# A change to a kernel

A Trainium2 kernel in raw Bass. Each change is traced through the code before it is run; then its result is given, and at the end why.

## The inputs

The reference program's inputs, by name, type and shape:

~~~text
x: float32 [8, 512, 256]
itok_B_0_8: int32 [8]
condB_tauraws: float32 [8]
cond_256: float32 [8, 64]
condB_bn2: float32 [8]
cond_1024: float32 [8, 256]
L0_cond_W1: float32 [10, 256, 64]
L0_cond_b1: float32 [10, 64]
L0_cond_W2: float32 [10, 64, 256]
L0_cond_b2: float32 [10, 256]
L0_cond_gamma: float32 [10, 256]
L0_cond_beta: float32 [10, 256]
L0_ffn_Wg: float32 [8, 256]
L0_ffn_W1: float32 [8, 256, 1024]
L0_ffn_b1: float32 [8, 1024]
L0_ffn_W2: float32 [8, 1024, 256]
L0_ffn_b2: float32 [8, 256]
L1_cond_tau_ctx: float32 []
L1_cond_Wg: float32 [256, 512]
L1_cond_bg: float32 [256]
L1_cond_Wn1: float32 [64, 256]
L1_cond_bn1: float32 [64]
L1_cond_Wsoma: float32 [256, 256]
L1_cond_bsoma: float32 [256]
L1_cond_Wtemp: float32 [256, 256]
L1_cond_btemp: float32 [256]
L1_cond_Wout: float32 [256, 256]
L1_cond_gamma: float32 [256]
L1_cond_beta: float32 [256]
L1_ffn_router_w: float32 [64, 256]
L1_ffn_w_gate: float32 [64, 256, 192]
L1_ffn_w_up: float32 [64, 256, 192]
L1_ffn_w_down: float32 [64, 192, 256]
L1_ffn_ws_gate_up: float32 [256, 384]
L1_ffn_ws_down: float32 [192, 256]
~~~

## The kernel

This version passes the check below. Parts that the changes do not touch are left out, as marked.

~~~python
from contextlib import ExitStack
import concourse.bass as bass
from concourse import mybir
F32 = mybir.dt.float32
F32R = mybir.dt.float32r
BF16 = mybir.dt.bfloat16
I32 = mybir.dt.int32
U32 = mybir.dt.uint32
ALU = mybir.AluOpType
ACT = mybir.ActivationFunctionType
AX = mybir.AxisListType
P = 128
B, S, H = 8, 512, 256
TOK = B * S
CT = H // P
# ... lines 16 to 20 left out
HD = D // 2
DRIVES, TRACES = 3, 3
HN = H // 4
E1, TOPK, CAP, FF1 = 64, 8, 128, 192
# ... lines 25 to 30 stand in the diff
def level(m, per=1):
    return (m + 1 + CREDIT) * per
def wait_moved(eng, sem, m, per):
    if not isinstance(m, int) or m >= 0:
        eng.wait_ge(sem, (m + 1) * per)
def settle(eng, tally):
    eng.sem_inc(tally, 1)
def build(nc, t):
    ctx = ExitStack()
    credited = []
    def sb(name, shape, dt=F32):
        return ctx.enter_context(nc.sbuf_tensor(name, shape, dt))
    def sem(name, per=1):
        s = ctx.enter_context(nc.semaphore(name))
        if per:
            credited.append((s, per))
        return s
    out = t["out"]
    x_rows = t["x"].rearrange("b s h -> (b s) h")
    n0_rows = nc.dram_tensor("n0_rows", (TOK, H), F32, kind="Internal").ap()
# ... lines 51 to 53 left out
    z_rows = nc.dram_tensor("z_rows", (TOK + P, ZW), F32, kind="Internal").ap()
    with ctx:
        ident = sb("ident", [P, P])
# ... lines 57 to 61 left out
        before = sb("before", [NT, NT], BF16)
# ... lines 63 to 67 left out
        gam0 = sb("gam0", [P, B, CT])
        bet0 = sb("bet0", [P, B, CT])
# ... lines 70 to 76 left out
        router = sb("router", [P, CT, E1])
# ... lines 78 to 92 left out
        mask_all = sb("mask_all", [P, E1, NT], BF16)
# ... lines 94 to 97 left out
        def sb(name, shape, dt=F32):
            return ctx_of[0].enter_context(nc.sbuf_tensor(name, shape, dt))
# ... lines 100 to 104 left out
        idxT = sb("idxT", [P, B, E0], I32)
# ... lines 106 to 134 left out
        xg0 = [sb(f"xg0_{p}", [P, 4, H]) for p in range(2)]
        ex_raw = sb("ex_raw", [P, CT, S])
        ex_hi = [sb(f"ex_hi{p}", [P, CT, S], F32R) for p in range(2)]
        ex_lo = [sb(f"ex_lo{p}", [P, CT, S], F32R) for p in range(2)]
# ... lines 139 to 167 left out
        zrow = sb("zrow", [P, TT, ZW])
        zT = sb("zT", [P, CT, S])
        top8 = sb("top8", [P, TT, 8])
        rep = sb("rep", [P, TT, E1])
        neg = sb("neg", [P, TT, E1])
        mask = sb("mask", [P, TT, E1])
        ex = sb("ex", [P, TT, E1])
# ... lines 175 to 187 left out
        meta = sb("meta", [P, 4, 3])
        cb = sb("cb", [P, 4])
        cmp = sb("cmp", [P, 4, P])
        pos = sb("pos", [P, 4])
# ... lines 192 to 198 stand in the diff
                 for i in range(RING)]
        wex = [w[:, 0:CT * 2 * FF1 + H] for w in wring]
        wdb = [w[:, CT * 2 * FF1 + H:WW] for w in wring]
        sg1 = [sb(f"sg1_{p}", [P, FF1]) for p in range(2)]
# ... lines 203 to 205 left out
        share = [sb(f"share{i}", [P, 1]) for i in range(4)]
        bank = ctx.enter_context(nc.psum_tensor("bank", [P, 8, 512], F32))
        def two(n):
            return bank[:, n:n + 2, :]
        def rows4(n):
            return bank[:, n:n + 2, :].rearrange("p k (j c) -> p (k j) c", c=H)
        decay = bank[:, 7, 0:D + 1]
        def h1_bank(n):
# ... lines 214 to 219 stand in the diff
        LAST = slice(P - FR, P)
        assert FR == P - FR
        loaded0 = sem("loaded0", 0)
        loaded1 = sem("loaded1", 0)
        x1_set = sem("x1_set", 0)
        z_dummy = sem("z_dummy", 0)
        zeros_set = sem("zeros_set", 0)
        ident_set = sem("ident_set", 0)
        consts = sem("consts", 0)
        tally = sem("tally", 0)
        prep1 = sem("prep1", 0)
        prep1a = sem("prep1a", 0)
        N_CONST0 = 2
        a_x = [sem(f"a_x{p}", 16) for p in range(2)]
        a_in = [sem(f"a_in{p}", 16 * 6) for p in range(2)]
        a_stored = [sem(f"a_stored{p}", 16) for p in range(2)]
        a_xTm, a_xT, a_hm, a_h, a_ad, a_y, a_mv, a_rstd, a_nrm, a_nT, a_yT, a_lgm, a_lg = (
            sem("a_" + n) for n in ("xTm", "xT", "hm", "h", "ad", "y", "mv", "rstd", "nrm", "nT", "yT", "lgm", "lg"))
        credits = [len(credited)]
        k_sub, k_exp, k_prob, k_pT, k_sel, k_idx, k_lists, k_rev, k_tab = (
            sem("k_" + n, 0) for n in ("sub", "exp", "prob", "pT", "sel", "idx", "lists", "rev", "tab"))
        b_w1, b_w2 = sem("b_w1", 16), sem("b_w2", 32)
# ... lines 242 to 247 stand in the diff
            sem("b_" + n) for n in ("T", "exT", "hm", "h", "o", "oa", "out"))
        credits.append(len(credited))
        c_m8, c_t8, c_mod, c_gb, c_scan, c_add = (sem("c_" + n) for n in ("m8", "t8", "mod", "gb", "scan", "add"))
        c_no = sem("c_no", TT)
        c_mst = sem("c_mst", 16)
        c_mdl = [sem(f"c_mdl{n}", 16) for n in range(2)]
        c_pad, e_pad = sem("c_pad", 0), sem("e_pad", 0)
        c_in = [sem(f"c_in{p}", 16) for p in range(2)]
        c_xr, c_zst, c_ost = sem("c_xr", 16), sem("c_zst", 16), sem("c_ost", 16)
        (c_Tm, c_x1T, c_ctx, c_wgm, c_wgt, c_gat, c_h1m, c_h1, c_som, c_so, c_u,
         c_tem, c_gt, c_pr, c_om, c_mv, c_rs, c_zm, c_zT, c_lgm, c_neg, c_ex, c_top, c_zr,
         c_bm, c_bt, c_hsB, c_am, c_at, c_hsA, c_dm, c_fin) = (
            sem("c_" + n) for n in (
                "Tm", "x1T", "ctx", "wgm", "wgt", "gat", "h1m", "h1", "som", "so", "u",
                "tem", "gt", "pr", "om", "mv", "rs", "zm", "zT", "lgm", "neg", "ex", "top", "zr",
# ... lines 263 to 269 stand in the diff
            sem("e_" + n) for n in ("ms", "R", "Rc", "B", "S", "G", "slot", "T", "xT", "gu", "sg", "h", "hT", "hc", "d", "ys"))
        block = ctx.enter_context(nc.Block())
        def grant(eng, lo, hi):
            for s, per in credited[lo:hi]:
                eng.sem_inc(s, CREDIT * per)
# ... lines 275 to 290 left out
        def _(sp):
            def a_load(b):
# ... lines 293 to 296 left out
                sp.dma_start(w1c[p][:, :, :], t["aW1"].rearrange("l (c p) a -> l p c a", p=P)[bass.ds(lang, 1), :, :, :].rearrange("l p c a -> (l p) c a")).then_inc(a_in[p], 16)
                sp.dma_start(w2c[p][0:AD, :], t["aW2"][bass.ds(lang, 1), :, :].rearrange("l a c -> (l a) c")).then_inc(a_in[p], 16)
                sp.dma_start(w2c[p][AD:AD + 1, :], t["ab2"][bass.ds(lang, 1), :]).then_inc(a_in[p], 16)
                sp.dma_start(b1c[p][:, :], t["ab1"][bass.ds(lang, 1), :].rearrange("l a -> a l")).then_inc(a_in[p], 16)
                sp.dma_start(gam0[:, b, :], t["agam"][bass.ds(lang, 1), :, :].rearrange("l p c -> (l p) c")).then_inc(a_in[p], 16)
                sp.dma_start(bet0[:, b, :], t["abet"][bass.ds(lang, 1), :, :].rearrange("l p c -> (l p) c")).then_inc(a_in[p], 16)
            for b in range(B):
                a_load(b)
            def b_load(g, last):
                for q in range(2):
                    e = 2 * g + q
                    sp.wait_ge(b_w1l, level(e - 1))
                    sp.dma_start(w1s[:, :].rearrange("p (c f) -> p c f", c=CT), t["fW1"].rearrange("e (c p) f -> e p c f", p=P)[bass.ds(e, 1), :, :, :].rearrange("e p c f -> (e p) c f")).then_inc(b_w1, 16)
                    sp.wait_ge(b_w2l, level(e - 1))
                    sp.wait_ge(b_oa, level(2 * (e - 2) + 1))
                    sp.dma_start(w2s[:, :].rearrange("p (f c) -> p f c", c=H), t["fW2"].rearrange("e (f p) c -> e p f c", p=P)[bass.ds(e, 1), :, :, :].rearrange("e p f c -> (e p) f c")).then_inc(b_w2, 16)
                    sp.dma_start(b2r[q][:, :], t["fb2"][bass.ds(e, 1), :].to_broadcast([P, H])).then_inc(b_w2, 16)
# ... lines 314 to 370 left out
            for e in range(RING, E1):
# ... lines 372 to 374 left out
        def _(pool):
            G = nc.gpsimd
            G.memset(ident[:, :], 0.0)
            pool.drain()
            G.memset(hT[AD:AD + 1, :], 1.0)
            pool.drain()
            G.affine_select(out=ident[:, :], in_=ident[:, :], compare_op=ALU.not_equal, fill=1.0, base=0,
                            pattern=[[-1, P]], channel_multiplier=1)
            pool.drain().then_inc(ident_set, 1)
            G.memset(ws_db[0:P - FR, :], 0.0)
            pool.drain()
            G.memset(tri[:, :], 1.0)
            pool.drain()
            G.memset(before[:, :], 1.0)
            pool.drain()
            G.memset(mhalf[:, :], -0.5)
            pool.drain()
            G.iota(iota_f[:, :], [[1, P]], base=0, channel_multiplier=0, allow_small_or_imprecise_dtypes=True)
            pool.drain()
            G.iota(iota_p[:, :], [[0, 1]], base=0, channel_multiplier=1, allow_small_or_imprecise_dtypes=True)
            pool.drain()
            G.iota(dummy_row[:, :], [[0, 1]], base=TOK, channel_multiplier=1, allow_small_or_imprecise_dtypes=True)
            pool.drain()
            G.iota(rowbase[:, :], [[0, 1]], base=0, channel_multiplier=S // E0)
            pool.drain()
            G.memset(Rx[:, :, P + 2], 1.0)
            pool.drain()
            G.iota(Rx[:, :, P + 1], [[0, 4]], base=0, channel_multiplier=P, allow_small_or_imprecise_dtypes=True)
            pool.drain()
            G.memset(flip[:, :], 0.0)
            pool.drain()
            G.affine_select(out=flip[:, :], in_=flip[:, :], compare_op=ALU.not_equal, fill=1.0, base=1 - P,
# ... lines 407 to 409 left out
            G.affine_select(out=tri[:, :], in_=tri[:, :], compare_op=ALU.is_ge, fill=0.0, base=0,
                            pattern=[[1, P]], channel_multiplier=-1)
            pool.drain()
            G.affine_select(out=before[:, :], in_=before[:, :], compare_op=ALU.is_ge, fill=0.0, base=-1,
# ... lines 414 to 416 left out
            def a_pow(b):
# ... lines 418 to 420 left out
                G.tensor_scalar(veps[:, :], mv[p][:, :, 1], EPS, None, ALU.add)
                pool.drain()
                G.tensor_tensor(rstd[p][:, :], veps[:, :], mhalf[:, :], ALU.pow).then_inc(a_rstd, 1)
# ... lines 424 to 426 left out
            for first in (True, False):
# ... lines 428 to 430 left out
                G.tensor_tensor(lo[0][:, :], src[:, :], hi[0][:, :].bitcast(F32), ALU.subtract).then_inc(split, 1)
# ... lines 432 to 435 left out
            def b_gather(g, r):
                p, e, s = r & 1, 2 * g + (r >> 1), 4 * g + r
                pool.wait_ge(b_T, level(s - 2))
                settle(pool, tally)
                G.tensor_copy(take[p][:, :], idxT[:, 4 * p:4 * p + 4, bass.ds(e, 1)].rearrange("p b e -> p (b e)")).then_inc(b_take, 1)
                pool.wait_ge(b_take, level(s))
                settle(pool, tally)
# ... lines 443 to 448 stand in the diff
                wait_moved(pool, b_put[p], e - 1, 64)
                settle(pool, tally)
                G.tensor_copy(put[p][:, :], idxT[:, 4 * p:4 * p + 4, bass.ds(e, 1)].rearrange("p b e -> p (b e)")).then_inc(b_place, 1)
                pool.wait_ge(b_place, level(s))
                settle(pool, tally)
            def b_put_rows(r, j):
                p = r & 1
                G.indirect_dma_start(x1_rows[:, :], bass.IndirectOffsetOnAxis(ap=put[p][:, j:j + 1], axis=0),
                                     ob[p][:, j, :], None, compute_op=ALU.add).then_inc(b_put[p], 16)
# ... lines 458 to 461 left out
            def rstd_of(q):
                pool.wait_ge(c_mv, level(q))
                pool.wait_ge(c_no, level(q - 1, TT))
                G.tensor_scalar(veps1[:, :], mv1[:, :, 1], 4 * EPS, None, ALU.add)
                G.tensor_scalar(shift1[:, :], mv1[:, :, 0], -1.0, None, ALU.mult)
                pool.drain()
                G.tensor_tensor(rstd1[:, :], veps1[:, :], mhalf[:, :], ALU.pow)
                pool.drain()
                G.tensor_tensor(shift1[:, :], shift1[:, :], rstd1[:, :], ALU.mult).then_inc(c_rs, 1)
            def drive_of(b, d):
# ... lines 472 to 476 left out
                G.tensor_tensor(drive[n % DRIVES], gb[d % 2],
                                md[d // HD][:, d % HD, :].unsqueeze(1).to_broadcast([P, CT, S]), ALU.mult).then_inc(c_u, 1)
            def add_trace(b, d):
# ... lines 480 to 483 left out
                G.tensor_tensor(acc[b % 2][:, :, :], acc[b % 2][:, :, :], trace[((D - 1) * b + d - 1) % TRACES], ALU.add).then_inc(c_add, 1)
            def b_group(g, last):
                for r in range(4):
                    if r < 2:
                        b_gather(g, r + 2)
                    elif not last:
# ... lines 490 to 496 stand in the diff
                if on(b - 2):
                    rstd_of(b - 2)
                if on(b - 1):
                    drive_of(b - 1, 7)
# ... lines 501 to 526 left out
                if b == B:
                    pool.wait_ge(c_add, added(B - 1, D - 1))
                    for r in range(RING):
                        o = G.memset(wdb[r][0:P - FR, :], 0.0)
                    o.then_inc(e_pad, 1)
            def front_only():
# ... lines 533 to 538 left out
                drive_of(0, 2)
                b_put_rows(3, 3)
                G.memset(hsB[0:P - FR, :], 0.0).then_inc(c_pad, 1)
            conditioning(front_only, step)
# ... lines 543 to 551 stand in the diff
                pool.wait_ge(e_ys, level(e))
# ... lines 553 to 566 stand in the diff
                           odd_rows[0:TOK, :].rearrange("(a r) c -> a (r c)", a=P),
                           accum_op=ALU.add, max_dma_last_dim=8192).then_inc(e_sum, 16)
        @block.scalar
        def _(act):
# ... lines 571 to 582 left out
            def a_back(b):
                act.wait_ge(a_nT, level(b))
                act.wait_ge(a_lgm, level(b - 1))
                for c in range(CT):
                    o = A.activation(yT[:, c, :], bank[:, 5 + c, :], ACT.Identity,
                                     bias=bet0[:, b, c:c + 1], scale=gam0[:, b, c:c + 1])
                o.then_inc(a_yT, 1)
            def a_store(b):
                p = b % 2
                act.wait_ge(a_nrm, level(b))
                act.dma_start(n0_rows[b * S:(b + 1) * S, :].rearrange("(t p) c -> p t c", p=P), nrm[p][:, :, :]).then_inc(a_stored[p], 16)
# ... lines 594 to 605 left out
            act.dma_start(z_rows[TOK:TOK + P, :], zeros[:, 0:ZW]).then_inc(z_dummy, 16)
# ... lines 607 to 644 left out
            WC = CT * FF0 // 4
# ... lines 646 to 653 left out
            def b_group(g, last):
                for r in range(4):
                    s, e, p, q = 4 * g + r, 2 * g + (r >> 1), r & 1, r >> 1
                    act.wait_ge(b_o, level(s - 1))
                    for f in range(FT0 + 1):
                        if f < FT0:
# ... lines 660 to 662 left out
                            A.activation(h1_raw[f % 4][:, :], bank[:, 2 + f % 4, :], ACT.Gelu_apprx_tanh,
                                         bias=b1_0[:, bass.ds(e, 1), f]).then_inc(b_h, 1)
# ... lines 665 to 827 left out
        def _(dve):
# ... lines 829 to 831 left out
            def a_front(b):
                p = b % 2
                dve.wait_ge(a_ad, level(b))
                V.tensor_tensor(y[p][:, :, :], rows4(3), xt[p][:, :, :], ALU.add).then_inc(a_y, 1)
# ... lines 836 to 882 left out
            for j in range(TT):
                V.tensor_tensor(prob[:, j % 2, j // 2, :].rearrange("p (b e) -> p b e", e=E0), lg0[:, :, j, :],
                                red0[:, :].rearrange("p (b t) -> p b t", t=TT)[:, :, j].unsqueeze(2).to_broadcast([P, B, E0]),
                                ALU.mult)
# ... lines 887 to 898 left out
            V.tensor_scalar(gidx_f[:, :], gidx_f[:, :], rowbase_f[:, :], None, ALU.add)
# ... lines 900 to 907 left out
            V.tensor_tensor(idx_f[:, :], idx, idx2, ALU.subtract)
            V.tensor_tensor(gateT[:, :, :].rearrange("p b e -> p (b e)"), val, val2, ALU.max)
            dve.drain()
            V.tensor_tensor(idx_f[:, :], idx_f[:, :], first_wins[:, :], ALU.mult)
            dve.drain()
            V.tensor_tensor(idxT[:, :, :].rearrange("p b e -> p (b e)"), idx_f[:, :], idx2, ALU.add)
            dve.drain().then_inc(k_tab, 1)
            WC = CT * FF0 // 4
            def w_lo(e, q, first, n):
# ... lines 917 to 919 left out
                at = slice(n * WC, (n + 1) * WC)
                o = V.tensor_tensor(lo[q][:, at], src[:, at], hi[q][:, at].bitcast(F32), ALU.subtract)
                if n == 3:
                    o.then_inc(split, 1)
            def b_exT_out(s, p):
                dve.wait_ge(b_T, level(s))
                for j in range(4):
                    for c in range(CT):
                        b = 4 * p + j
                        o = V.tensor_scalar(ex_raw[:, c, j * P:(j + 1) * P], bank[:, c, j * P:(j + 1) * P],
                                            gam0[:, b, c:c + 1], bet0[:, b, c:c + 1], ALU.mult, ALU.add)
                o.then_inc(b_xraw, 1)
                dve.drain()
                dve.wait_ge(b_hm, level(8 * (s - 2) + 7))
                V.tensor_copy(ex_hi[p][:, :, :], ex_raw[:, :, :])
                dve.drain()
                V.tensor_tensor(ex_lo[p][:, :, :], ex_raw[:, :, :], ex_hi[p][:, :, :].bitcast(F32),
                                ALU.subtract).then_inc(b_exT, 1)
            def b_o_out(g, r):
# ... lines 939 to 941 left out
                V.tensor_tensor(ob[p][:, :, :], rows4(6), b2r[q][:, :].unsqueeze(1).to_broadcast([P, 4, H]),
                                ALU.add).then_inc(b_oa, 1)
                dve.drain()
                V.tensor_tensor(ob[p][:, :, :], ob[p][:, :, :],
                                gateT[:, 4 * p:4 * p + 4, bass.ds(e, 1)].to_broadcast([P, 4, H]),
                                ALU.mult).then_inc(b_out, 1)
            def b_group(g, last):
                for r in range(4):
# ... lines 950 to 952 left out
                    for f in range(FT0):
                        dve.wait_ge(b_hi, level(8 * s + f))
                        V.tensor_tensor(h1_lo[:, f, :], h1_raw[f % 4][:, :], h1_hi[:, f, :].bitcast(F32),
                                        ALU.subtract).then_inc(b_lo, 1)
                    if not (last and r == 3):
                        b_exT_out(4 * g + r + 1, (r + 1) & 1)
# ... lines 959 to 965 stand in the diff
            V.tensor_scalar(btemp_h[:, :], btemp_h[:, :], 0.5, None, ALU.mult)
            V.tensor_scalar(bn2_h[:, :], bn2_h[:, :], 0.5, None, ALU.mult)
            V.tensor_reduce(blend_m[:, :], blend[:, :, :], AX.X, ALU.max)
            dve.drain()
            V.tensor_tensor(blend[:, :, :], blend[:, :, :], blend_m[:, :].unsqueeze(2).to_broadcast([P, CT, D]), ALU.subtract)
            dve.drain().then_inc(prep1a, 1)
            dve.wait_ge(prep1, 1)
            V.tensor_scalar(alpha[:, :], alpha[:, :], 1.0, None, ALU.add)
            V.tensor_reduce(blend_s[:, :], blend[:, :, :], AX.X, ALU.add)
# ... lines 975 to 978 left out
            V.tensor_scalar(blend_s[:, :], blend_s[:, :], 0.25, None, ALU.mult)
            dve.drain()
            V.tensor_tensor(blend[:, :, :], blend[:, :, :], blend_s[:, :].unsqueeze(2).to_broadcast([P, CT, D]), ALU.mult)
            dve.drain().then_inc(prep1a, 1)
            def scan_unit(b, d):
# ... lines 984 to 991 left out
                for c in range(CT):
                    o = V.tensor_tensor_scan(dst[:, c, :], decay[:, d:d + 1].to_broadcast([P, S]),
                                             drive[(D * b + d) % DRIVES][:, c, :], 0.0, ALU.mult, ALU.add)
                o.then_inc(c_scan, 1)
            def add_trace(b, d):
# ... lines 997 to 1000 left out
                V.tensor_tensor(acc[b % 2][:, :, :], acc[b % 2][:, :, :], trace[((D - 1) * b + d - 1) % TRACES], ALU.add).then_inc(c_add, 1)
            def ctx_scan(n, held=decay):
                dve.wait_ge(c_x1T, level(n))
                dve.wait_ge(c_wgm, level(n - 1))
                for c in range(CT):
                    o = V.tensor_tensor_scan(ctxT[:, c, :], held[:, D:D + 1].to_broadcast([P, S]), x1T[:, c, :],
                                             0.0, ALU.mult, ALU.add)
                o.then_inc(c_ctx, 1)
            def gate_in(n):
                dve.wait_ge(c_wgt, level(n))
                dve.wait_ge(c_gb, level(D * (n - 2) + D - 1))
                V.scalar_tensor_tensor(gated2[n % 2], two(2), 1.0, x1T, ALU.add,
                                       ALU.mult).then_inc(c_gat, 1)
            def gate_soma(q):
# ... lines 1015 to 1017 left out
                V.scalar_tensor_tensor(prodT[:, :, :], two(4), 1.0, soma[q % 2][:, :, :], ALU.add,
                                       ALU.mult).then_inc(c_pr, 1)
# ... lines 1020 to 1028 left out
            lgp = bank[:, 0, 0:TT * E1].rearrange("p (t e) -> p t e", e=E1)
            def to_exponents():
                V.tensor_tensor(neg[:, :, :], lgp, top8[:, :, 0:1].to_broadcast([P, TT, E1]), ALU.subtract).then_inc(c_neg, 1)
# ... lines 1032 to 1050 left out
            def shared_b(q):
# ... lines 1052 to 1055 left out
                V.tensor_tensor(hsB[LAST, :], hsB[LAST, :], bank[LAST, 2, :], ALU.mult).then_inc(c_hsB, 1)
            def shared_a(q):
# ... lines 1058 to 1060 left out
                V.tensor_tensor(hsA[:, :], hsA[:, :], bank[:, 3, :], ALU.mult).then_inc(c_hsA, 1)
            def route_weights(q):
# ... lines 1063 to 1070 left out
                V.tensor_tensor(zrow[:, :, H:ZW], mask[:, :, :], wsum[:, :].unsqueeze(2).to_broadcast([P, TT, E1]),
                                ALU.mult).then_inc(c_zr, 1)
            def finish(q):
# ... lines 1074 to 1076 left out
                V.scalar_tensor_tensor(ost[:, :, :], rows4(4), 0.5, xr[:, :, :], ALU.mult, ALU.add).then_inc(c_fin, 1)
            def prep(k, part):
                if part == 0:
                    dve.wait_ge(e_R, level(k - 1))
                    V.tensor_copy(mstat[:, :, :], mask_all[:, bass.ds(4 * k, 4), :]).then_inc(e_ms, 1)
                elif part == 1:
                    dve.wait_ge(e_R, level(k))
                    dve.wait_ge(e_G, level(k - 1))
                    V.tensor_copy(Rx[:, :, 0:P], bank[0:NT, prep_bank(k), :].rearrange("p (i s) -> p i s", i=4)).then_inc(e_Rc, 1)
                elif part == 2:
                    dve.wait_ge(e_B, level(k))
                    V.tensor_copy(Bf[:, :], bank[0:NT, prep_bank(k) + 1, 508:512])
                    dve.drain()
                    V.tensor_tensor(Bn[:, :], Bf[:, :], Rx[:, :, P - 1], ALU.add)
                    V.tensor_copy(Rx[:, :, P], Bf[:, :])
                    dve.drain()
                    slot_no = iota_f[0:NT, :].unsqueeze(1).to_broadcast([NT, 4, P])
                    V.tensor_tensor(ge[:, :, :], slot_no, Bf[:, :].unsqueeze(2).to_broadcast([NT, 4, P]), ALU.is_ge)
                    V.tensor_tensor(lt[:, :, :], slot_no, Bn[:, :].unsqueeze(2).to_broadcast([NT, 4, P]), ALU.is_lt)
                    dve.drain()
                    V.tensor_tensor(sel[:, :, :], ge[:, :, :], lt[:, :, :], ALU.mult).then_inc(e_S, 1)
                else:
                    grp = rows4(prep_bank(k))
                    dve.wait_ge(e_G, level(k))
                    V.tensor_copy(meta[:, :, :], grp[:, :, P:P + 3])
                    dve.drain()
                    V.tensor_scalar(cb[:, :], meta[:, :, 0], -1.0, iota_p[:, :], ALU.mult, ALU.add)
                    dve.drain()
                    V.tensor_tensor(cmp[:, :, 0:P - 1], grp[:, :, 0:P - 1], cb[:, :].unsqueeze(2).to_broadcast([P, 4, P - 1]), ALU.is_le)
                    dve.drain()
                    V.tensor_reduce(pos[:, :], cmp[:, :, 0:P - 1], AX.X, ALU.add)
                    dve.drain()
                    V.scalar_tensor_tensor(slot_f[:, :], pos[:, :], dummy_row[:, :], meta[:, :, 1], ALU.subtract, ALU.add)
                    dve.drain()
                    V.tensor_tensor(slot_g[:, :], slot_f[:, :], meta[:, :, 2], ALU.mult)
                    dve.drain()
                    V.tensor_scalar(slots[:, bass.ds(4 * k, 4)], slot_g[:, :], dummy_row[:, :], None, ALU.add).then_inc(e_slot, 1)
# ... lines 1114 to 1123 left out
            def last_share():
                pick(B - 1)
                shared_b(B - 1)
                prep(0, 1)
                route_weights(B - 1)
                prep(0, 2)
                shared_a(B - 1)
                prep(0, 3)
                prep(1, 0)
                finish(B - 1)
                prep(1, 1)
# ... lines 1135 to 1185 left out
                dve.drain()
            conditioning(front_only, step)
            dve.drain()
            def xgT_out(e):
# ... lines 1190 to 1198 stand in the diff
                dve.wait_ge(e_sg, level(e))
                dve.wait_ge(e_hT, level(e - 2))
                V.scalar_tensor_tensor(hrow[e % 2][:, :], bank[:, 4 + e % 2, FF1:2 * FF1], share[e % 4][:, :],
                                       sg1[e % 2][:, :], ALU.mult, ALU.mult).then_inc(e_h, 1)
            xgT_out(0)
# ... lines 1204 to 1212 stand in the diff
                    dve.drain()
# ... lines 1214 to 1223 stand in the diff
            grant(pe, credits[1], credits[2])
            pe.wait_ge(ident_set, 1)
            pe.wait_ge(loaded0, 16 * N_CONST0)
            def a_xT_in(b):
# ... lines 1228 to 1230 left out
                for c in range(CT):
                    for j in range(TT):
                        o = T.transpose(bank[:, c, j * P:(j + 1) * P], xt[p][:, j, c * P:(c + 1) * P], ident[:, :])
                o.then_inc(a_xTm, 1)
            def a_hidden(b):
# ... lines 1236 to 1239 left out
                for c in range(CT):
                    o = T.matmul(bank[0:AD, 2, :], w1c[p][:, c, :], xT[:, c, :], start=(c == 0), stop=(c == CT - 1))
                o.then_inc(a_hm, 1)
            def a_adapted(b):
# ... lines 1244 to 1246 left out
                for j in range(TT):
                    o = T.matmul(rows4(3)[:, j, :], hT[:, j * P:(j + 1) * P], w2c[p][:, :], start=True, stop=True)
                o.then_inc(a_ad, 1)
            def a_backT(b):
# ... lines 1251 to 1253 left out
                for c in range(CT):
                    for j in range(TT):
                        o = T.transpose(bank[:, 5 + c, j * P:(j + 1) * P], nrm[p][:, j, c * P:(c + 1) * P], ident[:, :])
                o.then_inc(a_nT, 1)
            def a_logits(b):
                pe.wait_ge(a_yT, level(b))
                pe.wait_ge(a_lg, level(b - 1))
                for j in range(TT):
                    for c in range(CT):
                        o = T.matmul(bank[:, 7, j * E0:(j + 1) * E0], yT[:, c, j * P:(j + 1) * P], wg0[:, c, :],
# ... lines 1264 to 1280 left out
            for j in range(TT // 2):
                o = T.transpose(bank[:, 0, j * P:(j + 1) * P], prob[:, j, :, :].rearrange("p h n -> p (h n)"), ident[:, :])
            o.then_inc(k_pT, 1)
            pe.wait_ge(k_sel, 1)
            T.transpose(bank[:, 1, 0:P], gval[:, :], ident[:, :])
            T.transpose(bank[:, 1, P:2 * P], gidx_f[:, :], ident[:, :]).then_inc(k_idx, 1)
            pe.wait_ge(k_lists, 1)
            T.matmul(bank[:, 2, 0:B * E0], flip[:, :], lists[:, 0, 1, :], start=True, stop=True)
            T.matmul(bank[:, 2, B * E0:2 * B * E0], flip[:, :], lists[:, 1, 1, :], start=True, stop=True).then_inc(k_rev, 1)
            pe.wait_ge(k_tab, 1)
            def b_T_in(s, p, m):
                wait_moved(pe, b_got[p], m, 64)
                pe.wait_ge(b_xraw, level(s - 1))
                for j in range(4):
                    for c in range(CT):
                        o = T.transpose(bank[:, c, j * P:(j + 1) * P], xg0[p][:, j, c * P:(c + 1) * P], ident[:, :])
                o.then_inc(b_T, 1)
            def b_group(g, last):
                for r in range(4):
# ... lines 1300 to 1302 left out
                    pe.wait_ge(b_exT, level(s))
                    for f in range(FT0):
                        pe.wait_ge(b_h, level(8 * s + f - 4))
                        for c in range(CT):
                            at = slice(c * FF0 + f * P, c * FF0 + (f + 1) * P)
                            for n, (w, x) in enumerate(((w1_hi, ex_hi), (w1_hi, ex_lo), (w1_lo, ex_hi))):
                                o = T.matmul(bank[:, 2 + f % 4, :], w[q][:, at], x[p][:, c, :],
# ... lines 1310 to 1316 stand in the diff
                    for j in range(4):
                        rows = slice(j * P, (j + 1) * P)
                        for f in range(FT0):
                            if j == 0:
                                pe.wait_ge(b_lo, level(8 * s + f))
                            for n, (x, w) in enumerate(((h1_hi, w2_hi), (h1_hi, w2_lo), (h1_lo, w2_hi))):
                                o = T.matmul(rows4(6)[:, j, :], x[:, f, rows], w[q][:, f * H:(f + 1) * H],
# ... lines 1324 to 1328 left out
            def project(o_banks, w, src):
                for n in range(CT):
                    k = len(src)
                    for c in range(k):
                        o = T.matmul(bank[:, o_banks + n, :], w[:, c, n * P:(n + 1) * P], src[c], start=(c == 0),
                                     stop=(c == k - 1))
                return o
            def x1T_in(n):
# ... lines 1337 to 1341 left out
                for c in range(CT):
                    for j in range(TT):
                        o = T.transpose(bank[:, 4 + c, j * P:(j + 1) * P], x1t[n % 2][:, j, c * P:(c + 1) * P], ident[:, :])
                o.then_inc(c_Tm, 1)
            def h1_in(n):
                pe.wait_ge(c_x1T, level(n))
                pe.wait_ge(c_t8, level(n - 1))
                for c in range(CT):
                    o = T.matmul(bank[0:HN, h1_bank(n), :], wn1[:, c, :], x1T[:, c, :], start=(c == 0), stop=(c == CT - 1))
# ... lines 1351 to 1357 left out
            def t8_in(n):
                pe.wait_ge(c_h1, level(n))
                T.matmul(bank[0:D, h1_bank(n), :], wn2[:, :], h1T[:, :], start=True, stop=True).then_inc(c_m8, 1)
# ... lines 1361 to 1367 left out
            def out_in(q):
                pe.wait_ge(c_pr, level(q))
                pe.wait_ge(c_top, level(q - 1))
                for j in range(TT):
                    for c in range(CT):
                        o = T.matmul(rows4(0)[:, j, :], prodT[:, c, j * P:(j + 1) * P], wout[:, c, :],
                                     start=(c == 0), stop=(c == CT - 1))
                o.then_inc(c_om, 1)
            def z_in(q):
                for j in range(TT):
                    pe.wait_ge(c_no, level(q - 1, TT) + (j + 1 if z_bank(q) else TT))
                    for c in range(CT):
                        o = T.transpose(bank[:, z_bank(q) + c, j * P:(j + 1) * P], zrow[:, j, c * P:(c + 1) * P], ident[:, :])
                o.then_inc(c_zm, 1)
            def logits_in(q):
                pe.wait_ge(c_zT, level(q))
                for j in range(TT):
                    for c in range(CT):
                        o = T.matmul(bank[:, 0, j * E1:(j + 1) * E1], zT[:, c, j * P:(j + 1) * P], router[:, c, :],
# ... lines 1387 to 1418 left out
            def prep(k, part):
                if part == 0:
                    pe.wait_ge(e_ms, level(k))
                    pe.wait_ge(e_slot, level(k - 1))
                    for i in range(4):
                        o = T.matmul(bank[0:NT, prep_bank(k), i * P:(i + 1) * P], mstat[:, i, :], tri[:, :], start=True, stop=True)
                    o.then_inc(e_R, 1)
                elif part == 1:
                    pe.wait_ge(e_Rc, level(k))
                    settle(pe, tally)
                    T.matmul(bank[0:NT, prep_bank(k) + 1, 508:512], before[:, :], Rx[:, :, P - 1], start=True, stop=True).then_inc(e_B, 1)
                else:
                    pe.wait_ge(e_S, level(k))
                    for i in range(4):
                        o = T.matmul(rows4(prep_bank(k))[:, i, 0:P + 3], sel[:, i, :], Rx[:, i, :], start=True, stop=True)
                    o.then_inc(e_G, 1)
# ... lines 1435 to 1442 left out
            def last_share():
                logits_in(B - 1)
                shared_b_in(B - 1)
                prep(0, 0)
                shared_a_in(B - 1, 0)
                prep(0, 1)
                shared_a_in(B - 1, 1)
                prep(0, 2)
                down_in(B - 1)
                prep(1, 0)
                prep(1, 1)
# ... lines 1454 to 1484 left out
            def row_0(j):
                if j == 0:
                    x1T_in(0)
                elif j == 1:
                    h1_in(0)
                    pe.wait_ge(prep1a, 2)
                elif j == 2:
                    t8_in(0)
# ... lines 1493 to 1510 stand in the diff
                pe.wait_ge(e_xT, level(e))
                pe.wait_ge(e_h, level(e - 2))
                for c in range(CT):
                    o = T.matmul(bank[:, 4 + e % 2, 0:2 * FF1], xgT[e % 4][:, c, :],
                                 wex[e % RING][:, c * 2 * FF1:(c + 1) * 2 * FF1], start=(c == 0), stop=(c == CT - 1))
                o.then_inc(e_gu, 1)
            def hidden_in(e):
                pe.wait_ge(e_h, level(e))
                pe.wait_ge(e_ys, level(e - 2))
                T.transpose(bank[:, 6 + e % 2, 0:P], hrow[e % 2][:, 0:P], ident[:, :])
                T.transpose(bank[:, 6 + e % 2, P:2 * P], hrow[e % 2][:, FR:FF1], ident[:, :]).then_inc(e_hT, 1)
            def down(e):
                pe.wait_ge(e_hc, level(e))
                if e == 0:
                    pe.wait_ge(e_pad, 1)
                w, o = wring[e % RING], bank[:, 6 + e % 2, H:2 * H]
                for n in range(2):
                    at = CT * 2 * FF1 + n * H
# ... lines 1529 to 1539 stand in the diff
                    rows_in(e + 2)
                if e >= 2:
# ... lines 1542 to 1551 stand in the diff
    ("cWn2T", "cond_256", "transposed"), ("cbn2", "condB_bn2", ""), ("blendT", "cond_1024", "transposed"),
    ("aW1", "L0_cond_W1", ""), ("ab1", "L0_cond_b1", ""), ("aW2", "L0_cond_W2", ""),
    ("ab2", "L0_cond_b2", ""), ("agam", "L0_cond_gamma", "columns"), ("abet", "L0_cond_beta", "columns"),
    ("fWgT", "L0_ffn_Wg", "transposed"), ("fW1", "L0_ffn_W1", ""), ("fb1", "L0_ffn_b1", "partition first"),
# ... lines 1556 to 1563 left out
def kernel(**inputs):
# ... lines 1565 to 1569 left out
    gate, up = (np.asarray(inputs[name]).reshape(E1, CT, P, FF1).swapaxes(1, 2) for name in ("L1_ffn_w_gate", "L1_ffn_w_up"))
    wdown = np.asarray(inputs["L1_ffn_w_down"])
    both = np.concatenate([gate, up], axis=-1).reshape(E1, P, CT * 2 * FF1)
    packed = {"mwp": np.concatenate([both, wdown[:, :P]], axis=-1), "mwd": wdown[:, P:]}
    for short, name, layout in LAYOUT:
        a = packed[short] if layout == "packed" else np.asarray(inputs[name])
        if layout == "transposed":
            a = a.T
        elif layout == "columns":
            a = a.reshape(*a.shape[:-1], -1, P).swapaxes(-1, -2)
        elif layout == "partition first":
# ... lines 1581 to 1590 left out
~~~

## The check

Each version is built for the chip and then run in the instruction-level simulator with its race detector on. The run must end, and the outputs must be finite and agree with the reference within bounds. A version can fail by a data race, a semaphore race, a deadlock, NaN or inf, wrong values, a read of memory that it has not written, or a refusal by the build. The simulator fills memory that was never written with NaN and refuses most reads of bytes that still belong to an earlier tile.

## Change 1, to the kernel above

~~~diff
--- before.py
+++ after.py
@@ -25,6 +25,7 @@
 NT = TOK // P
 ZW = H + E1
 RING = 11
+ROWS = 6
 WW = CT * 2 * FF1 + 2 * H
 EPS = 1e-5
 CREDIT = 12
@@ -192,7 +193,7 @@
         slot_f = sb("slot_f", [P, 4])
         slot_g = sb("slot_g", [P, 4])
         slots = sb("slots", [P, E1], I32)
-        xg1 = [sb(f"xg1_{i}", [P, ZW]) for i in range(4)]
+        xg1 = [sb(f"xg1_{i}", [P, ZW]) for i in range(ROWS)]
         xgT = [sb(f"xgT{i}", [P, CT, P]) for i in range(4)]
         HEADS = 4 * SLOT // WW
         wring = [(head[:, i * WW:(i + 1) * WW] if i < HEADS else body[:, (i - HEADS) * WW:(i - HEADS + 1) * WW])
@@ -214,6 +215,8 @@
             return 6 if n else 4
         def prep_bank(k):
             return 6 if k == 0 else 1
+        def prep_start(k):
+            return 4 * k - 8 - (0 if k < 4 else 1 if k == 4 else 2)
         def z_bank(q):
             return 6 if q == B - 1 else 0
         FR = FF1 - P
@@ -242,6 +245,8 @@
         b_w1h, b_w1l, b_w2h, b_w2l = sem("b_w1h"), sem("b_w1l"), sem("b_w2h"), sem("b_w2l")
         b_hi, b_lo, b_xraw = sem("b_hi"), sem("b_lo"), sem("b_xraw")
         b_got = [sem(f"b_got{p}", 0) for p in range(2)]
+        b_first = [sem(f"b_first{j}", 0) for j in range(4)]
+        b_T0 = sem("b_T0", 0)
         b_put = [sem(f"b_put{p}", 0) for p in range(2)]
         b_take, b_place = sem("b_take"), sem("b_place")
         b_T, b_exT, b_hm, b_h, b_o, b_oa, b_out = (
@@ -263,7 +268,7 @@
                 "bm", "bt", "hsB", "am", "at", "hsA", "dm", "fin"))
         credits.append(len(credited))
         e_w = [sem(f"e_w{i}", 0) for i in range(RING)]
-        e_got = [sem(f"e_got{i}", 0) for i in range(4)]
+        e_got = [sem(f"e_got{i}", 0) for i in range(ROWS)]
         e_put = [sem(f"e_put{p}", 0) for p in range(2)]
         e_sum = sem("e_sum", 0)
         (e_ms, e_R, e_Rc, e_B, e_S, e_G, e_slot, e_T, e_xT, e_gu, e_sg, e_h, e_hT, e_hc, e_d, e_ys) = (
@@ -443,6 +448,10 @@
                 for j in range(4):
                     G.indirect_dma_start(xg0[p][:, j, :], None, n0_rows[:, :],
                                          bass.IndirectOffsetOnAxis(ap=take[p][:, j:j + 1], axis=0)).then_inc(b_got[p], 16)
+            def b_gather_first():
+                for j in range(4):
+                    G.indirect_dma_start(xg0[0][:, j, :], None, n0_rows[:, :],
+                                         bass.IndirectOffsetOnAxis(ap=idxT[:, j, 0:1], axis=0)).then_inc(b_first[j], 16)
             def b_put_index(g, r):
                 p, e, s = r & 1, 2 * g + (r >> 1), 4 * g + r
                 pool.wait_ge(b_out, level(s))
@@ -490,7 +499,8 @@
                         b_gather(g + 1, r - 2)
                     if not (last and r == 3):
                         b_scatter(g, r)
-            b_gather(0, 0)
+            b_gather_first()
+            pool.sem_inc(b_take, 1)
             b_gather(0, 1)
             ffn(pool, b_group)
             def step(b):
@@ -543,9 +553,9 @@
             pool.wait_ge(z_dummy, 16 * 6)
             pool.wait_ge(c_zst, level(B - 1, 16))
             def e_gather(e):
-                i = e % 4
+                i = e % ROWS
                 pool.wait_ge(e_slot, level(e // 4))
-                pool.wait_ge(e_xT, level(e - 4))
+                pool.wait_ge(e_xT, level(e - ROWS))
                 G.indirect_dma_start(xg1[i][:, :], None, z_rows[:, :],
                                      bass.IndirectOffsetOnAxis(ap=slots[:, e:e + 1], axis=0)).then_inc(e_got[i], 16)
             def e_scatter(e):
@@ -553,14 +563,17 @@
                 wait_moved(pool, e_put[e % 2], e // 2 - 1, 16)
                 G.indirect_dma_start((out, odd_rows)[e % 2][:, :], bass.IndirectOffsetOnAxis(ap=slots[:, e:e + 1], axis=0),
                                      ys[e % 4][:, :], None, compute_op=ALU.add).then_inc(e_put[e % 2], 16)
-            for e in range(4):
+            for e in range(ROWS):
                 e_gather(e)
             pool.wait_ge(c_ost, level(B - 1, 16))
+            ahead_to = ROWS
             for e in range(E1 + 3):
-                if e + 4 < E1:
-                    e_gather(e + 4)
                 if e >= 3:
                     e_scatter(e - 3)
+                goal = min(E1, e + 1 + ROWS) if e > 3 else 8
+                for n in range(ahead_to, goal):
+                    e_gather(n)
+                ahead_to = goal
             for p in range(2):
                 wait_moved(pool, e_put[p], E1 // 2 - 1, 16)
             pool.dma_start(out[0:TOK, :].rearrange("(a r) c -> a (r c)", a=P),
@@ -959,7 +972,21 @@
                     if not (last and q == 1):
                         for n in range(4):
                             w_lo(2 * g + q + 1, 1 - q, p == 0, n)
-            b_exT_out(0, 0)
+            def b_exT_first():
+                for j in range(4):
+                    at = slice(j * P, (j + 1) * P)
+                    dve.wait_ge(b_T0, j + 1)
+                    for c in range(CT):
+                        o = V.tensor_scalar(ex_raw[:, c, at], bank[:, (0, 1, 6, 7)[j], c * P:(c + 1) * P], gam0[:, j, c:c + 1], bet0[:, j, c:c + 1],
+                                            ALU.mult, ALU.add)
+                    if j == 3:
+                        o.then_inc(b_xraw, 1)
+                    dve.drain()
+                    V.tensor_copy(ex_hi[0][:, :, at], ex_raw[:, :, at])
+                    dve.drain()
+                    o = V.tensor_tensor(ex_lo[0][:, :, at], ex_raw[:, :, at], ex_hi[0][:, :, at].bitcast(F32), ALU.subtract)
+                o.then_inc(b_exT, 1)
+            b_exT_first()
             ffn(dve, b_group)
             dve.wait_ge(loaded1, 16 * N_LOADED1)
             V.tensor_scalar(bg_h[:, :], bg_h[:, :], 0.5, None, ALU.mult)
@@ -1190,9 +1217,9 @@
                 i = e % 4
                 dve.wait_ge(e_T, level(e))
                 dve.wait_ge(e_gu, level(e - 4))
-                V.tensor_copy(share[i][:, :], xg1[i][:, H + e:H + e + 1])
+                V.tensor_copy(share[i][:, :], xg1[e % ROWS][:, H + e:H + e + 1])
                 for c in range(CT):
-                    o = V.tensor_scalar(xgT[i][:, c, :], bank[:, 3 * (i % 2), c * P:(c + 1) * P],
+                    o = V.tensor_scalar(xgT[i][:, c, :], bank[:, 3 * (e % 2), c * P:(c + 1) * P],
                                         gam1[:, c:c + 1], bet1[:, c:c + 1], ALU.mult, ALU.add)
                 o.then_inc(e_xT, 1)
             def hidden(e):
@@ -1204,9 +1231,9 @@
             xgT_out(1)
             prep(1, 2)
             for e in range(E1):
-                k, i = e // 4, e % 4
-                if k + 2 < E1 // 4 and i == 0 and k:
-                    prep(k + 2, 0)
+                for k in range(3, E1 // 4):
+                    if e == prep_start(k):
+                        prep(k, 0)
                 hidden(e)
                 if e == 0:
                     prep(1, 3)
@@ -1214,10 +1241,11 @@
                     prep(2, 0)
                 if e + 2 < E1:
                     xgT_out(e + 2)
-                if k == 0 and i > 0:
-                    prep(2, i)
-                elif 0 < k and k + 2 < E1 // 4 and i < 3:
-                    prep(k + 2, i + 1)
+                if 0 < e < 4:
+                    prep(2, e)
+                for k in range(3, E1 // 4):
+                    if 0 <= e - prep_start(k) < 3:
+                        prep(k, e - prep_start(k) + 1)
         @block.tensor
         def _(pe):
             T = nc.tensor
@@ -1310,7 +1338,7 @@
                                              start=(c == 0 and n == 0), stop=(c == CT - 1 and n == 2))
                         o.then_inc(b_hm, 1)
                     if not (last and r == 3):
-                        b_T_in(s + 1, 1 - p, 2 * g + (r + 1) // 2)
+                        b_T_in(s + 1, 1 - p, 2 * g + (r + 1) // 2 - p)
                     if p == 0:
                         pe.wait_ge(b_w2l, level(e))
                     pe.wait_ge(b_oa, level(s - 1))
@@ -1493,18 +1521,24 @@
                     wg_in(0)
                 else:
                     soma_in(0)
-            b_T_in(0, 0, 0)
+            def b_T_first():
+                for j in range(4):
+                    pe.wait_ge(b_first[j], 16)
+                    for c in range(CT):
+                        o = T.transpose(bank[:, (0, 1, 6, 7)[j], c * P:(c + 1) * P], xg0[0][:, j, c * P:(c + 1) * P], ident[:, :])
+                    o.then_inc(b_T0, 1)
+                pe.sem_inc(b_T, 1)
+            b_T_first()
             ffn(pe, b_group)
             def front_only():
                 pe.wait_ge(b_oa, level(2 * E0 - 1))
             conditioning(front_only, step)
             pe.wait_ge(c_fin, level(B - 1))
             def rows_in(e):
-                i = e % 4
-                wait_moved(pe, e_got[i], e // 4, 16)
+                wait_moved(pe, e_got[e % ROWS], e // ROWS, 16)
                 pe.wait_ge(e_xT, level(e - 2))
                 for c in range(CT):
-                    o = T.transpose(bank[:, 3 * (i % 2), c * P:(c + 1) * P], xg1[i][:, c * P:(c + 1) * P], ident[:, :])
+                    o = T.transpose(bank[:, 3 * (e % 2), c * P:(c + 1) * P], xg1[e % ROWS][:, c * P:(c + 1) * P], ident[:, :])
                 o.then_inc(e_T, 1)
             def gate_up(e):
                 wait_moved(pe, e_w[e % RING], e // RING, 32)
@@ -1529,11 +1563,11 @@
                     m = T.matmul(o, hidT[e % 2][:, n, :], w[:, at:at + H], start=(n == 0), stop=(n == 1))
                 m.then_inc(e_d, 1)
             rows_in(0)
-            rows_in(1)
             for e in range(E1 + 2):
-                k, i = e // 4, e % 4
                 if e < E1:
                     gate_up(e)
+                if e == 0:
+                    rows_in(1)
                 if 0 < e <= E1:
                     hidden_in(e - 1)
                 if e + 2 < E1:
@@ -1542,10 +1576,11 @@
                     down(e - 2)
                 if e == 0:
                     prep(1, 2)
-                if k == 0 and i > 0:
-                    prep(2, i - 1)
-                elif 0 < k and k + 2 < E1 // 4 and i < 3:
-                    prep(k + 2, i)
+                if 0 < e < 4:
+                    prep(2, e - 1)
+                for k in range(3, E1 // 4):
+                    if 0 <= e - prep_start(k) < 3:
+                        prep(k, e - prep_start(k))
 N_LOADED1 = 22
 LAYOUT = [
     ("x", "x", ""), ("ids", "itok_B_0_8", ""), ("tau", "condB_tauraws", ""),
~~~

### Trace

1. Hunks, in order.
- `ROWS = 6`; `xg1` grows from 4 to 6 buffers; `prep_start(k)` is new.
- New semaphores: `b_first[0..3]` and `b_T0`. `e_got` grows to 6.
- Pool: `b_gather_first` replaces `b_gather(0, 0)`, followed by `pool.sem_inc(b_take, 1)`.
- Pool, expert phase: `e_gather` uses `e % ROWS`, waits `e_xT` at `e - ROWS`, and its issue order changes.
- DVE: `b_exT_first` reads banks 0, 1, 6, 7; `xgT_out` uses `e % ROWS`; the `prep` calls are rescheduled.
- PE: the `b_T_in` index loses `p`; `b_T_first` ends with `pe.sem_inc(b_T, 1)`; `rows_in(1)` moves behind `gate_up(0)`; the `prep` calls are rescheduled.

2. Space and names. `xg1` gains 2 * 320 * 4 = 2560 bytes per partition. The total cannot be formed, because `head`, `body` and others are left out. Seven semaphores are added to about 145 visible ones.

3. Are the first gather's index bytes and data right? The old code copied `idxT[:, 0:4, 0]` into `take[0]`; the new one reads `idxT[:, j, 0:1]` directly, so the indices are the same. DVE publishes `idxT` by `dve.drain().then_inc(k_tab, 1)`. The printed body of `b_gather` has no wait on that, so Pool's wait stands earlier, in left-out lines, and also covers the replacement at the same place.

4. `b_take`. `b_gather(0, 1)` waits `level(1)` = 14. Increments are 12 credit + 1 from `pool.sem_inc` + 1 from its own copy. All are needed to reach 14, so the copy is covered. The bare increment guards no data, since the first gather no longer uses `take`.

5. `b_got`. `b_got[0]` now lacks stage 0. For g=0, r=1, p=1: m = 0+1-1 = 0, waiting 64, the gather of stage 2. For r=3: m = 2-1 = 1, waiting 128, stage 4. For r=0: m = 0 on `b_got[1]`, stage 1. For r=2: m = 1, stage 3. For g=15 and r=1, m = 30, which is stage 62 on the even queue if such a stage exists. All counts fit.

6. Banks at the start of phase B. PE writes banks 0, 1, 6, 7 for j = 0..3, after `k_tab`. Bank 7 held the A logits, consumed before `prob`. Banks 5 and 6 were consumed before `a_yT`, on which `a_logits` waits. DVE reads bank j only after `b_T0 >= j + 1`, attached to the second transpose of that j, and PE writes never return to those banks in the loop. No PSUM collision there.
`b_T_in(1, ...)` rewrites banks 0 and 1 after `b_xraw level(0)`, incremented at j == 3 on the last `tensor_scalar`. The output matmul into banks 6 and 7 comes behind `b_exT level(0)`. Both are closed.

7. DVE arithmetic in `b_exT_first`. `ex_raw[:, c, at]` comes from columns c*128.. of token bank j, with `gam0[:, j, c]`, as before. A drain stands between raw and hi, and between hi and lo. The last `ex_lo` carries `b_exT`, so values agree.

8. Who tells Pool that `xg0[0]` is free? Old: the last transpose of `b_T_in(0,...)` carried `o.then_inc(b_T, 1)`. New: each j's second transpose carries `o.then_inc(b_T0, 1)`, and then `pe.sem_inc(b_T, 1)` follows alone. In group 0, r=0, Pool runs `b_gather(0, 2)`: p=0, s=2, `pool.wait_ge(b_T, level(0))` = 13. Counts are 12 credit + 1 bare increment = 13. It then copies `take[0]` and issues four gathers writing `xg0[0][:, j, :]`, including j=3.
Does the bare increment prove that the j=3 transposes have read `xg0[0]`? The Trainium skill (PSUM page, "Engine vs sequencer instructions") says that a semaphore operation on the sequencer waits only for dispatch of earlier engine instructions, and that an increment on a trailing nop is not a completion signal; it must be attached to the matmul or to a drain. No drain stands between. Pool waits for no `b_T0`, and `b_take` and `tally` come from Pool itself or carry nothing about PE's reads.
So the j=3 transposes reading `xg0[0]` and the gather writing it have no ordering edge. In time the copy and the descriptor work give slack, but slack is not an order, and the race detector looks for order.

9. Other users of that early increment. `b_exT_out(1, 1)` waits `b_T level(1)` = 14, which needs `b_T_in(1)`'s attached increment. PE matmuls complete in order, so that is sound. `b_gather(0, 3)` waits 14, also sound. Only the wait for 13 is weak.

10. Expert ring. Gather e waits `e_xT level(e - 6)`; that increment rides on the last `tensor_scalar` of `xgT_out(e - 6)`, behind the `share` copy and the PE transposes of the same buffer. `e_got[e % 6]` expects (e//6 + 1)*16: e=6 gives 32 on slot 0, e=63 gives 176 on slot 3. Good. Banks stay 3*(e%2), since i%2 equals e%2.

11. Does Pool block for ever? Gathers 4 and 5 wait `e_slot level(1)`, given by DVE `prep(1, 3)` after `hidden(0)`. That needs `gate_up(0)`, which needs row 0 only; PE `prep(1, 2)` needs rows 1 and 2, already issued.
Pool e=0 issues 6 and 7 (`e_xT` 0 and 1). e=4: scatter 1, then gathers 8, 9, 10 need slot 2, from DVE step 3, which needs rows up to 5. e=6: gather 12 needs slot 3, from DVE e=6 (start 4, parts at 4, 5, 6), needing row 8. e=10: gather 16 needs slot 4, ready at DVE e=9. k >= 5 is ready at 4k-8, before Pool's 4k-6. k=15 starts at 50. The last goal is 64 at e=57, and scatter 63 is at e=66. No cycle.

12. Prep overlap. k=2 uses steps 1-3 on PE, k=3 uses 4-6, k=4 uses 7-9, k=5 uses 10-12, k=6 starts at 14. From k=3 on, PE and DVE use the same starts. PE part 0 of k=4 at e=7 waits `e_slot level(3)`, given at DVE e=6, whose `e_G` came from PE e=6. This completes.

13. `rows_in(1)` after `gate_up(0)`: DVE's `xgT_out(0)` needs only `rows_in(0)`, so `gate_up(0)` proceeds. Closed.

14. Weighing. The counts, banks and ring are consistent. The one open place is `pe.sem_inc(b_T, 1)`, which releases `xg0[0]` to a gather before the transposes are known to have finished. The forecast is a data race on `xg0[0]`; it would pass only if the detector counts a bare increment on PE as following completion of earlier transposes.

Verdict before the run: it fails with a data race (chance of passing: 40 in 100).

### Result

The version failed with a data race.

~~~text
RaceCondition: Single-core race (core 0)
WRITE(xg0_0) without proper synchronization with prior op READ(xg0_0) which is PE instruction #247, but this WRITE is only synchronized with PE instructions through #246. The current op is SDMA packets on SWDGE queue 0 (qPoolDynamic) engines 0,1,2,3,4,5,6,7,8,9,10,11,12,13,14,15 (#8 on engine 0).
Prior Instruction I-7846 :  PE Matmult wait:S[b_first0]>=16 out=[dt.float32@bank_set:[[4096, 128], [1, 128]]] in=[dt.float32@ident_set:[[128, 128], [1, 128]], dt.float32@xg0_0_set:[[1024, 128], [1, 128]]] start_tensor_calc=True stop_tensor_calc=True is_transpose=True tile_size=(128, 128) tile_position=(0, 0) 
Current Instruction I-862 :  PL DMACopy out=[dt.float32@xg0_0_set:[[1024, 128], [1, 256]]] in=[dt.float32@n0_rows_set:[[256, 4096], [1, 256]], dt.int32@take0_set:[[4, 128], [1, 1]], R[Pool_last_index_860]] queue=qPoolDynamic mode=Copy oob_is_err=True cce_op=AluOpType.bypass single_packet=False ant_dge_precooked=False  update:S[b_got0]+=16
  Fi
~~~

## Trying a fix

Step 8 found it: the bare `pe.sem_inc(b_T, 1)` does not order the transposes' reads of `xg0[0]` before the gather. The message adds that not even PE #247, which waits `b_first0`, is covered, only #246. A repair must attach `b_T` to the last transpose; DVE's wait for `j == 3` then moves with it.

~~~diff
--- before.py
+++ after.py
@@ -976,5 +976,8 @@
                 for j in range(4):
                     at = slice(j * P, (j + 1) * P)
-                    dve.wait_ge(b_T0, j + 1)
+                    if j < 3:
+                        dve.wait_ge(b_T0, j + 1)
+                    else:
+                        dve.wait_ge(b_T, level(0))
                     for c in range(CT):
                         o = V.tensor_scalar(ex_raw[:, c, at], bank[:, (0, 1, 6, 7)[j], c * P:(c + 1) * P], gam0[:, j, c:c + 1], bet0[:, j, c:c + 1],
@@ -1527,6 +1530,5 @@
                     for c in range(CT):
                         o = T.transpose(bank[:, (0, 1, 6, 7)[j], c * P:(c + 1) * P], xg0[0][:, j, c * P:(c + 1) * P], ident[:, :])
-                    o.then_inc(b_T0, 1)
-                pe.sem_inc(b_T, 1)
+                    o.then_inc(b_T if j == 3 else b_T0, 1)
             b_T_first()
             ffn(pe, b_group)
~~~

`b_T` reaches 13 only when the last of the eight transposes completes, and matmuls complete in order, so Pool's gather of stage 2 follows every read of `xg0[0]`. DVE waits `b_T0` at 1, 2, 3 and then `b_T` at 13, so each count is still met and no bank is read early. No space is added. The risk is a second fault in the rescheduled expert phase or in left-out lines, though its traced counts hold. Chance of passing: 86 in 100.

The patched version passed the check.

The patched version ran to the end with no race reported and agreed with the reference; it was not run on a chip. The patch cures the fault: `b_T` at 13 now stands for all eight transposes, with no drain or wait added. It gives up no part of the change and no overlap. The sentence before the run that a repair "must attach `b_T` to the last transpose" was too strict: a drain behind the transposes that carries the increment would also give the order. The printed code shows no second place to mend. The ring, the `prep` schedule and the moved `rows_in(1)` passed together.

## Why change 1 failed

The Trainium skill (PSUM page) decides the case: a semaphore operation on the sequencer waits only until earlier engine instructions are dispatched, so with no wait or drain between, a standalone increment behind them does not show that they have completed. Before the change, `b_T_in(0, 0, 0)` ended with `o.then_inc(b_T, 1)` on its last transpose, which protected `xg0[0]`. By that rule a chip could overwrite rows still being read; the index copy and the DMA's latency give slack but no order.

The trace in hindsight. The forecast was right. Step 8 decided it, though it dwelt on "the j=3 transposes", while the message shows that the order was already missing at the transpose that waits on `b_first0`. Step 3 rested on left-out lines for Pool's wait on `k_tab`, and step 5 on an unprinted stage count. The failing run settles the doubt in step 14: the detector does not count a bare PE increment as completion of earlier transposes. It left steps 10 to 13 open, since it stopped in the first gathers; the patched version ran through the expert phase and bears out their conclusion that nothing there blocks or races.

To carry over. When a completion increment is moved off an engine instruction into a standalone `sem_inc` on the same engine, find every wait whose data or buffer reuse rests on that count alone. For those, let the increment ride on the producing instruction, on a later one that completes after it, or on a drain.
